# A change to a kernel

A Trainium2 kernel in Tile. Each change is traced through the code before it is run; then its result is given, and at the end why.

## The inputs

The reference program's inputs, by name, type and shape:

~~~text
x: float32 [64, 1024, 14, 14]
L0_conv_w1: float32 [256, 1024, 1, 1]
L0_conv_b1: float32 [256]
L0_conv_g1: float32 [256]
L0_conv_be1: float32 [256]
L0_conv_w2: float32 [256, 256, 3, 3]
L0_conv_b2: float32 [256]
L0_conv_g2: float32 [256]
L0_conv_be2: float32 [256]
L0_conv_w3: float32 [1024, 256, 1, 1]
L0_conv_b3: float32 [1024]
L0_conv_g3: float32 [1024]
L0_conv_be3: float32 [1024]
L0_conv_residual_scale: float32 [1]
L1_conv_w1: float32 [256, 1024, 1, 1]
L1_conv_b1: float32 [256]
L1_conv_g1: float32 [256]
L1_conv_be1: float32 [256]
L1_conv_w2: float32 [256, 256, 3, 3]
L1_conv_b2: float32 [256]
L1_conv_g2: float32 [256]
L1_conv_be2: float32 [256]
L1_conv_w3: float32 [1024, 256, 1, 1]
L1_conv_b3: float32 [1024]
L1_conv_g3: float32 [1024]
L1_conv_be3: float32 [1024]
L1_conv_residual_scale: float32 [1]
~~~

## The kernel

This version passes the check below.

~~~python
import itertools
from contextlib import ExitStack
from functools import partial
import concourse.bass as bass
import concourse.tile as tile
from concourse import masks, mybir
from concourse._compat import with_exitstack
FP = mybir.dt.float32
AF = mybir.ActivationFunctionType
ALU = mybir.AluOpType
P = 128
N, C, H, W = 64, 1024, 14, 14
HW = H * W
M = 256
CS = C // P
MS = M // P
G = 2
T = N // G
PX = G * HW
WH = W // 2
EPS = 1e-5
NPX = N * HW
CH = 2
NT = NPX // (CH * P)
NZT = 4
LAG = 14
GI = 8
NG = N // GI
GPX = GI * HW
RT, NF = 4, 6
LINE = GI * W
BUFS = dict(u=3, t=3, r=4, sums=4, diffs=2, v=2, ms=3, f=2)
PARTS = 5
FOUR = 3, 4
NKS = [4 if i in FOUR else 5 for i in range(NF)]
NK = max(NKS)
D0, D1D2, D3, D1, D2 = range(5)
D0M2, SUM, DIFF, D3M1 = range(4)
B1, G1, BE1, B2, G2, BE2 = (MS * i for i in range(6))
B3, G3, BE3 = (6 * MS + CS * i for i in range(3))
RS = 6 * MS + 3 * CS
NPAR = RS + 1
NROW = M
@with_exitstack
def bottlenecks(ctx: ExitStack, tc: tile.TileContext, x, w1s, w2s, w3s, pars, out):
    nc = tc.nc
    keep = ctx.enter_context(tc.tile_pool(name="keep", bufs=1))
    small = ctx.enter_context(tc.tile_pool(name="small", bufs=2))
    dram = ctx.enter_context(tc.tile_pool(name="dram", bufs=1, space=bass.MemoryType.DRAM))
    y_all = keep.tile([P, MS, NPX], FP, tag="y", name="y")
    y_grp = y_all.rearrange("p s (g h l) -> p s g h l", g=NG, h=H)
    mids = [dram.tile([P, CS * PX], FP, tag=f"mid{t}", name=f"mid{t}") for t in range(T)]
    us = [
        [dram.tile([P, MS, MS, NKS[i], P], FP, tag=f"u{b}_{i}", name=f"u{b}_{i}") for i in range(NF)]
        for b in range(2)
    ]
    def two(t, s):
        j = t % (GI // G)
        return y_grp[:, s, t // (GI // G), :, j * G * W : (j + 1) * G * W]
    class Psum:
        def __init__(self, scope, cycle, **bufs):
            self.pool = scope.enter_context(tc.tile_pool(name="psum", bufs=1, space=bass.MemoryType.PSUM))
            self.cycle, self.bufs = itertools.cycle(cycle), bufs
        def tile(self, n=PX, tag=None):
            tag = tag or next(self.cycle)
            return self.pool.tile([P, 512], FP, tag=tag, name=tag, bufs=self.bufs.get(tag, 1))[:, :n]
    def load_x(pool, b, t, parts=1):
        xt = pool.tile([P, CS, PX], FP, tag="x", name=f"x_{b}_{t}")
        n = CS // parts
        for i in range(parts):
            nc.sync.dma_start(
                out=xt[:, i * n : (i + 1) * n, :].rearrange("p s f -> p (s f)"),
                in_=(x[t] if b == 0 else mids[t])[:, i * n * PX : (i + 1) * n * PX],
            )
        return xt
    def load_w1(pool, b):
        w = pool.tile([P, MS, 2, CS // 2, P], FP, tag="w1", name=f"w1_{b}")
        for h in range(2):
            for o in range(MS):
                nc.scalar.dma_start(out=w[:, o, h], in_=w1s[b][:, o, h])
        return w
    def combine(pool, name, a):
        s = [pool.tile(a[0][0].shape, FP, tag=f"{name}s{i}", name=f"{name}s{i}") for i in range(4)]
        tc.keep_in_program_order(nc.vector.tensor_add(s[0], a[1][0], a[1][1]))
        nc.vector.tensor_sub(s[1], s[0], a[0][0])
        tc.keep_in_program_order(nc.vector.tensor_sub(s[2], a[0][0], a[1][0]))
        nc.vector.tensor_sub(s[3], a[0][1], s[1])
        return a, s
    def combine_w1(pool, w):
        return combine(pool, "w1", [[w[:, o, h] for h in range(2)] for o in range(MS)])
    def combine_w3(pool, w):
        n = CS // 2
        return combine(pool, "w3", [[w[:, s, o * n : (o + 1) * n] for s in range(MS)] for o in range(2)])
    def load_w3(pool, b):
        w = pool.tile([P, MS, CS, P], FP, tag="w3", name=f"w3_{b}")
        nc.sync.dma_start(out=w, in_=w3s[b])
        return w
    def matmul(*args, **kw):
        tc.keep_in_program_order(nc.tensor.matmul(*args, **kw))
    def filters(b, s, o, spare):
        first, second = spare
        w = 3 * P
        g = first[:, : 3 * w].rearrange("p (r m) -> p r m", r=3)
        even, quad = first[:, 3 * w : 4 * w], first[:, 4 * w : 5 * w]
        nc.sync.dma_start(out=g, in_=w2s[b][:, s, o])
        tc.keep_in_program_order(nc.vector.tensor_add(even, g[:, 0], g[:, 2]))
        nc.scalar.activation(even, even, AF.Copy, scale=-1.0 / 6)
        tc.keep_in_program_order(
            nc.vector.scalar_tensor_tensor(quad, g[:, 2], 4.0, g[:, 0], ALU.mult, ALU.add)
        )
        nc.scalar.activation(quad, quad, AF.Copy, scale=1.0 / 24)
        n = NK * P
        rest = first[:, 5 * w + n :]
        bases = {1: (even, -1.0 / 6), 2: (even, 1.0 / 6), 3: (quad, 1.0 / 12), 4: (quad, -1.0 / 12)}
        for i in range(NF):
            u = second[:, (i - 1) * n :] if i in bases else first[:, 3 * w :][:, (2 * w if i == 0 else 0) :]
            u = u[:, : NKS[i] * P].rearrange("p (k m) -> p k m", k=NKS[i])
            row, by = g[:, 0 if i == 0 else 2], 0.25 if i == 0 else 1.0
            if i in bases:
                base, by = bases[i]
                row = rest[:, :w] if i in FOUR else u[:, 0:3, :].rearrange("p k m -> p (k m)")
                nc.vector.scalar_tensor_tensor(row, g[:, 1], by, base, ALU.mult, ALU.add)
                by = 1.0
            if i in FOUR:
                r0, r1, r2 = (row[:, k * P : (k + 1) * P] for k in range(3))
                ends = rest[:, w : w + P]
                nc.vector.tensor_add(ends, r0, r2)
                nc.vector.tensor_add(u[:, SUM], ends, r1)
                nc.vector.tensor_sub(u[:, DIFF], ends, r1)
                nc.scalar.activation(u[:, SUM : DIFF + 1], u[:, SUM : DIFF + 1], AF.Copy, scale=0.5 * by)
                nc.scalar.activation(u[:, D0M2], r0, AF.Copy, scale=-by)
                nc.scalar.activation(u[:, D3M1], r2, AF.Copy, scale=by)
            else:
                if i not in bases:
                    nc.scalar.activation(u[:, 0:3, :].rearrange("p k m -> p (k m)"), row, AF.Copy, scale=by)
                nc.vector.tensor_sub(
                    u[:, D1 : D2 + 1], u[:, D0 : D3 + 1 : D3 - D0], u[:, D1D2 : D1D2 + 1].to_broadcast([P, 2, P])
                )
            nc.gpsimd.dma_start(out=us[b][i][:, s, o], in_=u)
    class Seven:
        def bank(self, tag):
            return self.psum.tile(self.n, self.prefix + tag)
        def p1(self):
            self.y = self.bank("y")
            yield from self.product(self.y, self.a[0][0], self.b[0][0], True)
            self.after1()
        def p2(self):
            self.x = self.bank("x")
            yield from self.product(self.x, self.a[0][1], self.b[1][0], True)
            self.after2()
        def p3(self):
            yield from self.product(self.p, self.s[3], self.b[1][1], False)
            self.after3()
        def p4(self):
            yield from self.product(self.y, self.a[1][1], self.t4, False)
            self.after4()
        def p5(self):
            self.p = self.bank("p")
            yield from self.product(self.p, self.s[0], self.t1, True)
            self.after5()
        def p6(self):
            yield from self.product(self.y, self.s[1], self.t2, False)
            self.after6()
        def p7(self):
            yield from self.product(self.y, self.s[2], self.t3, False)
            self.after7()
    def stream(items):
        before = None
        for now in items:
            yield from now.p1()
            if before is not None:
                yield from before.p3()
                yield from before.p4()
            yield from now.p6()
            if before is not None:
                before.end()
            yield from now.p2()
            yield from now.p5()
            yield from now.p7()
            before = now
        yield from before.p3()
        yield from before.p4()
        before.end()
    def act(*args, **kw):
        tc.keep_in_program_order(nc.scalar.activation(*args, **kw))
    class Conv1(Seven):
        prefix = "a"
        def __init__(self, psum, pool, xs, ts, w1, par, stats):
            self.psum, self.pool, self.ts, self.par, self.stats = psum, pool, ts, par, stats
            self.a, self.s = w1
            self.n = n = len(xs) * PX // 2
            px = [slice(0, n)] * 2 if len(xs) == 2 else [slice(0, n), slice(n, 2 * n)]
            self.b = [
                [xt[:, h * CS // 2 : (h + 1) * CS // 2, p] for xt, p in zip((xs[0], xs[-1]), px)] for h in range(2)
            ]
        def sum(self, i):
            return self.pool.tile([P, CS // 2, self.n], FP, tag=f"at{i}", name=f"at{i}")
        def product(self, bank, w, b, start):
            n = CS // 2
            for i in range(n):
                matmul(bank, w[:, i, :], b[:, i, :], start=start and i == 0, stop=i == n - 1, skip_group_check=True)
                yield
        def saved(self, tag):
            v = self.pool.tile([P, self.n], FP, tag=tag, name=tag)
            act(v, self.y, AF.Copy)
            return v
        def end(self):
            if self.ts[-1] == T - 1 - len(self.ts):
                summarize(self.stats, T // 2 - 1, T - len(self.ts), PX)
        def result(self, o, i, bank, more=None):
            bias = self.par[:, B1 + o : B1 + o + 1]
            if len(self.ts) == 2:
                y = whole = two(self.ts[i], o)
            else:
                whole = two(self.ts[0], o)
                y = whole[:, i * H // 2 : (i + 1) * H // 2]
            ps, more = (v and v.rearrange("p (h l) -> p h l", l=G * W) for v in (bank, more))
            if more is None:
                act(y, ps, AF.Identity, bias=bias)
            else:
                nc.vector.scalar_tensor_tensor(y, ps, bias, more, ALU.add, ALU.add)
            if len(self.ts) == 2 or o != i:
                nc.vector.bn_stats(self.stats[:, o, self.ts[i % len(self.ts)], :], whole)
        def after1(self):
            self.u1 = self.saved("au1")
            self.t1, self.t2, self.t3 = (self.sum(i) for i in range(1, 4))
            nc.vector.tensor_sub(self.t3, self.b[1][1], self.b[0][1])
            nc.vector.tensor_add(self.t2, self.t3, self.b[0][0])
            nc.vector.tensor_sub(self.t1, self.b[0][1], self.b[0][0])
        def after2(self):
            self.result(0, 0, self.x, self.u1)
        def after3(self):
            self.result(0, 1, self.p, self.u2)
        def after4(self):
            self.result(1, 0, self.y)
        def after5(self):
            pass
        def after6(self):
            self.u2 = self.saved("au2")
            self.t4 = self.sum(4)
            nc.vector.tensor_sub(self.t4, self.b[1][0], self.t2)
        def after7(self):
            self.result(1, 1, self.p, self.saved("au3"))
    class Conv3(Seven):
        prefix = "c"
        def __init__(self, psum, pool, xt, q, ys, sums, w3, aff, to):
            self.psum, self.pool, self.xt, self.n = psum, pool, xt, PX // 2
            self.o, self.to = (q, q + CS // 2), to
            (a, s), (self.scale, self.shift) = w3, aff
            self.a, self.s = [[w[:, q] for w in row] for row in a], [w[:, q] for w in s]
            self.b, (self.t1, self.t2, self.t3, self.t4) = ys, sums
            self.u12 = pool.tile([P, PX], FP, tag="cu12", name="cu12", bufs=2)
        def product(self, bank, w, b, start):
            matmul(
                bank.rearrange("p (h l) -> p h l", l=G * W), w, b, start=start, stop=True, skip_group_check=True
            )
            yield
        def saved(self, v, row):
            o = self.o[row]
            act(v, self.y, AF.Identity, scale=self.scale[:, o : o + 1])
            return v
        def part(self, row, i):
            return self.xt[:, self.o[row], i * self.n : (i + 1) * self.n]
        def add(self, row, i, bank):
            o, v = self.o[row], self.part(row, i)
            nc.vector.scalar_tensor_tensor(v, bank, self.scale[:, o : o + 1], v, ALU.mult, ALU.add)
        def relu(self, row):
            o = self.o[row]
            v = self.xt[:, o, :]
            act(v, v, AF.Relu, bias=self.shift[:, o : o + 1])
        def after1(self):
            self.saved(self.u12[:, : self.n], 0)
        def after6(self):
            self.saved(self.u12[:, self.n :], 0)
        def after2(self):
            self.add(0, 0, self.x)
        def after5(self):
            self.add(1, 1, self.p)
        def after7(self):
            u3 = self.saved(self.pool.tile([P, self.n], FP, tag="cu3", name="cu3", bufs=2), 1)
            nc.gpsimd.tensor_add(self.part(1, 1), self.part(1, 1), u3)
        def after3(self):
            self.add(0, 1, self.p)
            v = self.xt[:, self.o[0], :]
            nc.gpsimd.tensor_add(v, v, self.u12)
        def after4(self):
            self.add(1, 0, self.y)
        def end(self):
            for row in range(2):
                self.relu(row)
            if self.to is not None:
                nc.scalar.dma_start(out=self.to, in_=self.xt.rearrange("p s f -> p (s f)"))
    def plain_conv1(psum, t, xt, a, par, stats):
        banks = [psum.tile() for o in range(MS)]
        for h in range(2):
            for o, ps in enumerate(banks):
                for s in range(CS // 2):
                    matmul(ps, a[o][h][:, s], xt[:, h * CS // 2 + s], start=h + s == 0, stop=h + s == CS // 2)
        for o, ps in enumerate(banks):
            y = two(t, o)
            nc.scalar.activation(
                y, ps.rearrange("p (h l) -> p h l", h=H), AF.Identity, bias=par[:, B1 + o : B1 + o + 1]
            )
            nc.vector.bn_stats(stats[:, o, t, :], y)
    def norm(s, y, aff):
        scale, shift = aff
        nc.scalar.activation(y, y, AF.Relu, bias=shift[:, s : s + 1], scale=scale[:, s : s + 1])
    def norm_vector(s, y, aff):
        scale, shift = aff
        nc.vector.tensor_scalar(y, y, scale[:, s : s + 1], shift[:, s : s + 1], ALU.mult, ALU.add)
        nc.vector.tensor_scalar(y, y, 0.0, None, ALU.max)
    def conv2(psum, pool, b, par, aff, stats):
        pairs = [(g, p) for g in range(NG) for p in ((1, 2), (3, 4), (NF - 1, 0))]
        full = RT - 1
        moments = small.tile([P, MS, 2, NG - 2], FP, tag="moments", name="moments")
        center = small.tile([P, MS], FP, tag="center", name="center")
        first_stats = pool.tile([P, MS, PARTS, nc.vector.BN_STATS_DIM], FP, tag="first_stats", name="first_stats")
        idle = pool.tile([P, GPX], FP, tag="idle", name="idle")
        def rows(g, s, k, first, end):
            return y_grp[:, s, g, 4 * first + k - 1 : 4 * end + k - 4 : 4, :]
        def new(tag):
            return pool.tile([P, MS, RT, LINE], FP, tag=tag, name=tag, bufs=BUFS.get(tag, 1))
        def last(to, g, k, by, s=slice(0, MS)):
            nc.scalar.activation(to[:, s, RT - 1, :], y_grp[:, s, g, 4 * (RT - 1) + k - 1, :], AF.Copy, scale=by)
        def stt(to, a, by, c):
            nc.vector.scalar_tensor_tensor(to, a, by, c, ALU.mult, ALU.add)
        def combine(g, pair, between=None):
            ra, rb = new("r"), new("r")
            made = []
            def ready(i, r):
                lines = (full if i in (3, 4) else RT) * GI
                r = r.rearrange("p s r (i w) -> p s (r i) w", i=GI)[:, :, :lines]
                def half(tag):
                    v = pool.tile([P, MS, RT * GI, WH], FP, tag=tag, name=tag, bufs=BUFS[tag])
                    return v[:, :, :lines]
                sums, diffs = half("sums"), None
                nc.vector.tensor_add(sums, r[:, :, :, WH:], r[:, :, :, :WH])
                if i in FOUR:
                    diffs = half("diffs")
                    nc.vector.tensor_sub(diffs, r[:, :, :, :WH], r[:, :, :, WH:])
                    v = pool.tile([P, MS, RT * GI, W], FP, tag="v", name="v", bufs=BUFS["v"])[:, :, :lines]
                    for s in range(MS):
                        q = r[:, s].rearrange("p l (q c) -> p l q c", q=2)
                        nc.vector.tensor_sub(
                            v[:, s, :, 1 : W - 1].rearrange("p l (q c) -> p l q c", q=2),
                            q[:, :, :, 1:], q[:, :, :, : WH - 1],
                        )
                    nc.scalar.activation(v[:, :, :, 0], r[:, :, :, 0], AF.Copy)
                    nc.scalar.activation(v[:, :, :, W - 1], r[:, :, :, W - 1], AF.Copy, scale=-1.0)
                    r = v
                u = pool.tile([P, MS * MS * NK * P], FP, tag="u", name="u", bufs=BUFS["u"])
                u = u[:, : MS * MS * NKS[i] * P].rearrange("p (s o k m) -> p s o k m", s=MS, o=MS, m=P)
                nc.sync.dma_start(out=u, in_=us[b][i])
                made.append((i, lines, r, sums, diffs, u))
            both = slice(0, MS)
            if pair[0] == 1:
                t1, t2 = new("t"), new("t")
                slots = [both] if between is None else [slice(s, s + 1) for s in range(MS)]
                for part in slots:
                    if part.start:
                        between()
                    last(t1, g, 2, -3.0, part)
                    last(t2, g, 1, -3.0, part)
                    for s in range(part.start, part.stop):
                        stt(t1[:, s, :full], rows(g, s, 2, 0, full), -4.0, rows(g, s, 4, 0, full))
                        stt(t2[:, s, :full], rows(g, s, 1, 0, full), -4.0, rows(g, s, 3, 0, full))
                    nc.vector.tensor_add(ra[:, part], t1[:, part], t2[:, part])
                ready(1, ra)
                nc.vector.tensor_sub(rb, t1, t2)
                ready(2, rb)
            elif pair[0] == 3:
                t3, t4 = (new("t")[:, :, :full] for i in range(2))
                for t, k in ((t3, 4), (t4, 3)):
                    ins = nc.vector.tensor_sub(t, rows(g, both, k, 0, full), rows(g, both, k - 2, 0, full))
                    if g == 0:
                        tc.keep_in_program_order(ins)
                stt(ra[:, :, :full], t4, 2.0, t3)
                ready(3, ra)
                stt(rb[:, :, :full], t4, -2.0, t3)
                ready(4, rb)
            else:
                last(ra, g, 2, -4.0)
                last(rb, g, 1, -1.0)
                for s in range(MS):
                    stt(rb[:, s, :full], rows(g, s, 3, 0, full), -5.0, rows(g, s, 5, 0, full))
                    stt(ra[:, s, :full], rows(g, s, 2, 0, full), -5.0, rows(g, s, 4, 0, full))
                for s in range(MS):
                    stt(rb[:, s, :full], rows(g, s, 1, 0, full), 4.0, rb[:, s, :full])
                ready(NF - 1, rb)
                for s in range(MS):
                    stt(ra[:, s, 1:], rows(g, s, 0, 1, RT), 4.0, ra[:, s, 1:])
                ready(0, ra)
            return made
        def products(made, first):
            done = []
            for i, lines, r, sums, diffs, u in made:
                n = lines * WH
                four = i in FOUR
                def bank():
                    return psum.tile(2 * RT * GI * WH).rearrange("p (o n) -> p o n", o=MS)
                less = bank() if four else None
                m = bank()
                eos = [bank() for o in range(MS)]
                def shared(to, k, v, o, s):
                    nc.tensor.matmul(
                        to[:, o, :n], u[:, s, o, k], v[:, s].rearrange("p l c -> p (l c)"),
                        start=(s == 0), stop=(s == MS - 1),
                    )
                def columns(o, s, part):
                    odd, even = (eos[o][:, q, :n].rearrange("p (l c) -> p l c", c=WH) for q in range(2))
                    if four:
                        to, k, v = ((odd, D3M1, r[:, s, :, WH:]), (even, D0M2, r[:, s, :, :WH]))[part]
                        nc.tensor.matmul(to, u[:, s, o, k], v, start=(s == 0), stop=(s == MS - 1))
                        return
                    to, k, v = (
                        (odd, D1, r[:, s, :, WH:]),
                        (odd[:, :, : WH - 1], D3, r[:, s, :, WH + 1 :]),
                        (even, D2, r[:, s, :, :WH]),
                        (even[:, :, 1:], D0, r[:, s, :, : WH - 1]),
                    )[part]
                    start = s == 0 and part % 2 == 0
                    stop = s == MS - 1 and part % 2 == 1
                    if by_slot:
                        start, stop = s + part == 0, s == MS - 1 and part == 3
                    nc.tensor.matmul(to, u[:, s, o, k], v, start=start, stop=stop, skip_group_check=by_slot)
                by_slot = first and not done
                each = list(itertools.product(range(MS), range(MS)))
                if four:
                    for to, k, v in ((less, DIFF, diffs), (m, SUM, sums)):
                        for o, s in each:
                            shared(to, k, v, o, s)
                    for o in range(MS):
                        for part in range(2):
                            for s in range(MS):
                                columns(o, s, part)
                elif by_slot:
                    for s, o in each:
                        for part in range(4):
                            columns(o, s, part)
                    for o, s in each:
                        shared(m, D1D2, sums, o, s)
                else:
                    for o in range(MS):
                        for s in range(MS):
                            shared(m, D1D2, sums, o, s)
                        for part in range(4):
                            for s in range(MS):
                                columns(o, s, part)
                ms = pool.tile([P, MS, RT * GI * WH], FP, tag="ms", name="ms", bufs=BUFS["ms"])
                if i == 1:
                    for o in range(MS):
                        nc.scalar.activation(
                            ms[:, o, :n], m[:, o, :n], AF.Identity, bias=par[:, B2 + o : B2 + o + 1]
                        )
                else:
                    nc.scalar.activation(ms[:, :, :n], (less if four else m)[:, :, :n], AF.Copy)
                done.append((four, lines, m, ms, eos))
            return done
        def halves(f, lines):
            return f.rearrange("p o r (i q c) -> p o q (r i) c", i=GI, q=2)[:, :, :, :lines]
        def shared_part(item, f):
            four, lines, m, ms, eos = item
            if four:
                a, l = (v[:, :, : lines * WH].rearrange("p o (l c) -> p o l c", c=WH) for v in (m, ms))
                for q, op in enumerate((ALU.subtract, ALU.add)):
                    nc.vector.tensor_tensor(halves(f, lines)[:, :, q], a, l, op)
        def column(item, f, o):
            four, lines, m, ms, eos = item
            n = lines * WH
            to = more = halves(f, lines)[:, o]
            if not four:
                more = ms[:, o, None, :n].to_broadcast([P, 2, n]).rearrange("p q (l c) -> p q l c", c=WH)
            nc.vector.tensor_tensor(to, eos[o][:, :, :n].rearrange("p q (l c) -> p q l c", c=WH), more, ALU.add)
        def finish(g, pair, done, acc):
            fa, fb = new("f"), new("f")
            out_rows = [y_grp[:, :, g, k::4, :] for k in range(4)]
            to = {0: first_stats, NG - 1: stats[:, :, 1:]}.get(g)
            def stat(o, k, lines):
                if to is not None:
                    nc.vector.bn_stats(to[:, o, k, :], lines[:, o])
            if pair[0] in (1, 3):
                for item, f in zip(done, (fa, fb)):
                    shared_part(item, f)
                    for o in range(MS):
                        column(item, f, o)
            if pair[0] == 1:
                acc = new("fa"), new("fb")
                nc.vector.tensor_add(acc[0], fa, fb)
                nc.vector.tensor_sub(acc[1], fa, fb)
            elif pair[0] == 3:
                a, d = (v[:, :, :full] for v in acc)
                fa, fb = (v[:, :, :full] for v in (fa, fb))
                c, e = (new(tag)[:, :, :full] for tag in ("fc", "fd"))
                nc.vector.tensor_add(c, fa, fb)
                nc.vector.tensor_sub(e, fa, fb)
                for o in range(MS):
                    stt(out_rows[1][:, o, :full], e[:, o], 2.0, d[:, o])
                    stt(out_rows[2][:, o], c[:, o], 4.0, a[:, o])
                nc.vector.tensor_add(a, a, c)
                stt(d, e, 8.0, d)
                for o in range(MS):
                    stat(o, 1, out_rows[1][:, :, :full])
                    stat(o, 2, out_rows[2])
            else:
                a, d = acc
                end = y_grp[:, :, g, H - 1]
                shared_part(done[0], fa)
                for o in range(MS):
                    column(done[0], fa, o)
                    nc.vector.tensor_add(out_rows[3][:, o], d[:, o, :full], fa[:, o, :full])
                    stat(o, 3, out_rows[3])
                nc.vector.tensor_add(end, d[:, :, full], fa[:, :, full])
                for o in range(MS):
                    stat(o, 4, end)
                if g == NG - 1:
                    merge()
                for o in range(MS):
                    column(done[1], fb, o)
                    nc.vector.tensor_add(out_rows[0][:, o], a[:, o], fb[:, o])
                    stat(o, 0, out_rows[0])
                if g == 0:
                    begin()
            return acc
        def entry(half, count, mean, var):
            to = stats[:, :, 0, 3 * half : 3 * half + 3]
            nc.vector.memset(to[:, :, 0], float(count))
            nc.vector.tensor_copy(to[:, :, 1], mean)
            nc.vector.tensor_scalar(to[:, :, 2], var, float(count), None, ALU.mult)
        def begin():
            mv = small.tile([P, MS, nc.vector.BN_AGGR_DIM], FP, tag="mv_first", name="mv_first")
            for o in range(MS):
                nc.vector.bn_aggr(mv[:, o, :], first_stats[:, o].rearrange("p t f -> p (t f)"))
            nc.vector.tensor_scalar(center, mv[:, :, 0], -1.0, None, ALU.mult)
            entry(0, GPX, mv[:, :, 0], mv[:, :, 1])
        def moment(g, o, k):
            nc.scalar.activation(
                idle, y_all[:, o, g * GPX : (g + 1) * GPX], (AF.Identity, AF.Square)[k], bias=center[:, o : o + 1],
                accum_out=moments[:, o, k, g - 1 : g],
            )
        def merge():
            n = GPX * (NG - 2)
            m = small.tile([P, MS, 2], FP, tag="m12", name="m12")
            for o in range(MS):
                nc.vector.tensor_reduce(m[:, o], moments[:, o], mybir.AxisListType.X, ALU.add)
            nc.vector.tensor_scalar(m, m, 1.0 / n, None, ALU.mult)
            var = small.tile([P, MS], FP, tag="m12var", name="m12var")
            nc.vector.tensor_mul(var, m[:, :, 0], m[:, :, 0])
            nc.vector.tensor_sub(var, m[:, :, 1], var)
            nc.vector.tensor_sub(m[:, :, 0], m[:, :, 0], center)
            entry(1, n, m[:, :, 0], var)
        half = 8
        norm(0, y_grp[:, 0, 0], aff)
        norm_vector(1, y_grp[:, 1, 0, :half], aff)
        ahead = combine(*pairs[0], lambda: norm(1, y_grp[:, 1, 0, half:], aff))
        acc = None
        for k, (g, pair) in enumerate(pairs):
            if pair[0] == 1 and g + 1 < NG:
                for s in range(MS):
                    norm(s, y_grp[:, s, g + 1], aff)
            now, ahead = ahead, combine(*pairs[k + 1]) if k + 1 < len(pairs) else None
            acc = finish(g, pair, products(now, k == 0), acc)
            if g > 1 and pair[0] in (1, 3):
                for i in range(2):
                    moment(g - 1, (1, 3).index(pair[0]), i)
    def conv3(psum, t, o, w3):
        ps = psum.tile()
        for s in range(MS):
            matmul(
                ps.rearrange("p (h l) -> p h l", h=H), w3[:, s, o, :], two(t, s), start=(s == 0), stop=(s == MS - 1)
            )
        return ps
    def gram(psum, pool, aff, crow, beside):
        g0, g1 = psum.tile(M + 1, "cp"), psum.tile(P + 1, "ap")
        zts = [pool.tile([P, CH, M + 1], FP, tag=f"zt{i}", name=f"zt{i}") for i in range(NZT)]
        for zt in zts:
            nc.gpsimd.memset(zt[:, :, M:], 1.0)
        normed = 0
        def products(k, zt):
            for c in range(CH):
                first, last = k == 0 and c == 0, k == NT - 1 and c == CH - 1
                nc.tensor.matmul(g0, zt[:, c, 0:P], zt[:, c, :], start=first, stop=last)
                nc.tensor.matmul(g1, zt[:, c, P:M], zt[:, c, P:], start=first, stop=last)
        before = None
        for k in range(NT):
            while normed < NG and normed * GPX < (k + 3) * CH * P:
                px = [normed * GPX, (normed + 1) * GPX]
                if normed == 0:
                    px.insert(1, CH * P)
                for a, b in zip(px, px[1:]):
                    for s in range(MS):
                        norm(s, y_all[:, s, a:b], aff)
                normed += 1
            tp = psum.tile(CH * M)
            for c in range(CH):
                px = slice((k * CH + c) * P, (k * CH + c + 1) * P)
                for s in range(MS):
                    nc.tensor.transpose(tp[:, (c * MS + s) * P : (c * MS + s + 1) * P], y_all[:, s, px], ident)
            zt = zts[k % NZT]
            nc.vector.tensor_tensor(
                zt[:, :, :M], tp.rearrange("p (c m) -> p c m", c=CH),
                crow[:, None, :].to_broadcast([P, CH, M]), ALU.subtract,
            )
            if before is not None:
                products(*before)
            if k in beside:
                beside[k]()
            before = k, zt
        products(*before)
        return g0, g1
    def conv3_stats(psum, one, pool, grams, w3, ccol, mv):
        g0p, g1p = grams
        g0 = one.tile([P, M + 1], FP, tag="g0", name="g0")
        g1 = one.tile([P, P + 1], FP, tag="g1", name="g1")
        off = one.tile([P, P], FP, tag="goff", name="goff")
        nc.vector.tensor_scalar(g0, g0p, 1.0 / NPX, None, ALU.mult)
        nc.scalar.activation(g1, g1p, AF.Copy, scale=1.0 / NPX)
        nc.vector.tensor_scalar(off, g0[:, P:M], 2.0, None, ALU.mult)
        m = one.tile([P, MS, 2], FP, tag="zmean", name="zmean")
        for s, d in ((0, g0[:, M:]), (1, g1[:, P:])):
            nc.vector.tensor_copy(m[:, s, 1:2], d)
            nc.vector.tensor_add(m[:, s, 0:1], d, ccol[:, s : s + 1])
        quad = psum.tile(3 * CS, "ax").rearrange("p (o k) -> p o k", k=3)
        ones = one.tile([P, 1], FP, tag="ones", name="ones")
        nc.vector.memset(ones, 1.0)
        half = CS // 2
        q = pool.tile([P, MS, C], FP, tag="x", name="q")
        for h in range(2):
            cols = slice(h * half, (h + 1) * half)
            t0, t1 = psum.tile(half * P), psum.tile(half * P)
            matmul(t0, g0[:, 0:P], w3[:, 0, cols, :], start=True, stop=True)
            matmul(t1, off, w3[:, 0, cols, :], start=True, stop=False)
            matmul(t1, g1[:, 0:P], w3[:, 1, cols, :], start=False, stop=True)
            qs = [q[:, s, h * half * P : (h + 1) * half * P] for s in range(MS)]
            for s, t in ((0, t0), (1, t1)):
                nc.vector.tensor_mul(qs[s], t, w3[:, s, cols, :].rearrange("p o c -> p (o c)"))
            nc.vector.tensor_add(qs[0], qs[0], qs[1])
        for o in range(CS):
            for s in range(MS):
                matmul(quad[:, o, 0:2], w3[:, s, o, :], m[:, s, :], start=(s == 0), stop=(s == MS - 1))
        for o in range(CS):
            matmul(quad[:, o, 2:3], q[:, 0, o * P : (o + 1) * P], ones, start=True, stop=True)
        r = small.tile([P, CS, 3], FP, tag="quad", name="quad")
        nc.vector.tensor_copy(r, quad)
        nc.vector.tensor_copy(mv[:, :, 0], r[:, :, 0])
        sq = small.tile([P, CS], FP, tag="sq", name="sq")
        nc.vector.tensor_mul(sq, r[:, :, 1], r[:, :, 1])
        nc.vector.tensor_sub(mv[:, :, 1], r[:, :, 2], sq)
    def residual(psum, pool, b, t, w3, aff, made=()):
        scale, shift = aff
        xt = load_x(pool, b, t)
        to = mids[t] if b == 0 else out[t]
        step = 2 if b == 1 and t == T - 1 else CS
        for o in range(CS):
            ps = made[o] if o < len(made) else conv3(psum, t, o, w3)
            v = xt[:, o, :]
            nc.vector.scalar_tensor_tensor(v, ps, scale[:, o : o + 1], v, ALU.mult, ALU.add)
            nc.scalar.activation(v, v, AF.Relu, bias=shift[:, o : o + 1])
            if (o + 1) % step == 0:
                queue = nc.gpsimd if step == CS else nc.sync
                queue.dma_start(
                    out=to[:, (o + 1 - step) * PX : (o + 1) * PX],
                    in_=xt[:, o + 1 - step : o + 1, :].rearrange("p s f -> p (s f)"),
                )
        return xt
    def fused(psum, pool, xpool, first, w1, w3, aff, par, stats):
        xs = [first, load_x(xpool, 0, 1)]
        def last_convs():
            for t in range(1, T):
                if t + 1 < T:
                    xs.append(load_x(xpool, 0, t + 1))
                ys = [[two(t, s)[:, i * H // 2 : (i + 1) * H // 2] for i in range(2)] for s in range(MS)]
                sums = []
                for i in range(4):
                    v = pool.tile([P, PX // 2], FP, tag=f"ct{i}", name=f"ct{i}", bufs=2 if i > 1 else 1)
                    sums.append(v.rearrange("p (h l) -> p h l", l=G * W))
                t1, t2, t3, t4 = sums
                nc.vector.tensor_sub(t3, ys[1][1], ys[0][1])
                nc.vector.tensor_add(t2, t3, ys[0][0])
                nc.vector.tensor_sub(t1, ys[0][1], ys[0][0])
                nc.vector.tensor_sub(t4, ys[1][0], t2)
                for q in range(CS // 2):
                    yield Conv3(psum, pool, xs[t], q, ys, sums, w3, aff, mids[t] if q == CS // 2 - 1 else None)
        def first_convs():
            for t in range(T):
                yield Conv1(psum, pool, xs[t : t + 1], (t,), w1, par, stats)
        a, c = stream(first_convs()), stream(last_convs())
        for i in range(LAG):
            next(c)
        while True:
            more = next(a, "end"), next(c, "end")
            if more == ("end", "end"):
                break
    def stats_tile(n, name):
        return keep.tile([P, n, T, nc.vector.BN_STATS_DIM], FP, tag=f"stats{n}", name=name)
    def summarize(stats, half, end, count):
        n = stats.shape[1]
        mv = small.tile([P, n, 2, nc.vector.BN_AGGR_DIM], FP, tag=f"part{n}", name="part")
        bounds = 0, half, end
        for o in range(n):
            for h in range(2):
                nc.vector.bn_aggr(
                    mv[:, o, h, :], stats[:, o, bounds[h] : bounds[h + 1], :].rearrange("p t f -> p (t f)")
                )
        for h in range(2):
            to, c = stats[:, :, end - 1, 3 * h : 3 * h + 3], float(count * (bounds[h + 1] - bounds[h]))
            nc.vector.memset(to[:, :, 0:1], c)
            nc.vector.tensor_copy(to[:, :, 1:2], mv[:, :, h, 0:1])
            nc.vector.tensor_scalar(to[:, :, 2:3], mv[:, :, h, 1:2], c, None, ALU.mult)
    def aggregate(stats, first):
        n = stats.shape[1]
        mv = small.tile([P, n, nc.vector.BN_AGGR_DIM], FP, tag=f"mv{n}", name="mv")
        for o in range(n):
            nc.vector.bn_aggr(mv[:, o, :], stats[:, o, first:, :].rearrange("p t f -> p (t f)"))
        return mv
    def affine(mv, n, par, g, be, conv_bias=None):
        def tl(name):
            return small.tile([P, n], FP, tag=f"{name}{n}", name=name)
        v, sd, r, q = tl("v"), tl("sd"), tl("r"), tl("q")
        nc.scalar.activation(sd, mv[:, :, 1], AF.Sqrt, bias=eps)
        nc.vector.tensor_scalar(v, mv[:, :, 1], EPS, None, ALU.add)
        nc.vector.reciprocal(r, sd)
        nc.vector.tensor_mul(q, r, v)
        nc.vector.scalar_tensor_tensor(q, q, -0.5, r, ALU.mult, ALU.mult)
        nc.vector.scalar_tensor_tensor(r, q, 1.5, r, ALU.add, ALU.mult)
        scale, shift = tl("scale"), tl("shift")
        nc.vector.tensor_mul(scale, r, par[:, g : g + n])
        if conv_bias is None:
            off = mv[:, :, 0]
        else:
            off = tl("off")
            bias = par[:, conv_bias : conv_bias + n]
            nc.vector.tensor_add(off, mv[:, :, 0], bias)
            nc.vector.tensor_sub(off, off, bias)
        nc.vector.scalar_tensor_tensor(shift, off, -1.0, scale, ALU.mult, ALU.mult)
        nc.vector.tensor_add(shift, shift, par[:, be : be + n])
        return scale, shift
    def softplus(par):
        a = par[:, RS : RS + 1]
        def tl(name):
            return small.tile([P, 1], FP, tag=name, name=name)
        u, w, l, d, z = tl("u"), tl("w"), tl("l"), tl("d"), tl("z")
        nc.vector.tensor_scalar(u, a, -1.0, None, ALU.mult)
        nc.vector.tensor_tensor(u, u, a, ALU.min)
        nc.scalar.activation(u, u, AF.Exp)
        nc.vector.tensor_scalar(w, u, 1.0, None, ALU.add)
        nc.scalar.activation(l, w, AF.Ln)
        nc.vector.tensor_scalar(d, w, 1.0, None, ALU.subtract)
        nc.vector.tensor_scalar(z, d, 0.0, None, ALU.is_equal)
        nc.vector.tensor_add(d, d, z)
        nc.vector.reciprocal(d, d)
        nc.vector.tensor_mul(l, l, d)
        nc.vector.tensor_add(l, l, z)
        nc.vector.tensor_mul(l, l, u)
        sp = tl("sp")
        nc.vector.tensor_scalar(sp, a, 0.0, None, ALU.max)
        nc.vector.tensor_add(sp, sp, l)
        return sp
    ident = keep.tile([P, P], FP, tag="ident", name="ident")
    eps = keep.tile([P, 1], FP, tag="eps", name="eps")
    nc.vector.memset(eps, EPS)
    par = []
    stats1 = stats_tile(MS, "stats1_0")
    with tc.tile_pool(name="first", bufs=1) as one, tc.tile_pool(
        name="first_x", bufs=4
    ) as xpool, ExitStack() as scope:
        psum = Psum(scope, ["ps"], ps=4, ay=2)
        w1 = load_w1(one, 0)
        pair = [load_x(xpool, 0, t, 4 if t == 0 else 2) for t in range(2)]
        for b in range(2):
            p = keep.tile([P, NPAR], FP, tag=f"par{b}", name=f"par{b}")
            nc.scalar.dma_start(out=p, in_=pars[b][:, :NPAR])
            par.append(p)
        masks.make_identity(nc, ident)
        w1 = combine_w1(one, w1)
        for t, xt in enumerate(pair):
            plain_conv1(psum, t, xt, w1[0], par[0], stats1)
        def items():
            for t in range(2, T, 2):
                xs = [load_x(xpool, 0, t + i) for i in range(2)]
                yield Conv1(psum, one, xs, (t, t + 1), w1, par[0], stats1)
                if t % 4 == 2 and t // 4 < MS * MS:
                    piece = t // 4
                    spare = y_all[:, piece % MS, NPX // 2 :].rearrange("p (i f) -> i p f", i=2)
                    filters(0, piece // MS, piece % MS, spare)
        for _ in stream(items()):
            pass
    for b in range(2):
        pb = par[b]
        sp = softplus(pb)
        ccol = keep.tile([P, MS], FP, tag="ccol", name="ccol")
        nc.vector.tensor_scalar(ccol, pb[:, BE2 : BE2 + MS], 0.0, None, ALU.max)
        aff = affine(aggregate(stats1, T - 3 + b), MS, pb, G1, BE1)
        stats2 = keep.tile([P, MS, 1 + PARTS, nc.vector.BN_STATS_DIM], FP, tag="stats2", name=f"stats2_{b}")
        with tc.tile_pool(name=f"conv2_{b}", bufs=1) as pool, ExitStack() as scope:
            conv2(Psum(scope, ["ps"], ps=8), pool, b, pb, aff, stats2)
        with tc.tile_pool(name=f"last_{b}", bufs=1) as one, tc.tile_pool(
            name=f"last_x_{b}", bufs=4 if b == 0 else 5
        ) as xpool:
            w3 = load_w3(one, b)
            if b == 0:
                w1 = load_w1(one, b + 1)
            aff = affine(aggregate(stats2, 0), MS, pb, G2, BE2)
            with ExitStack() as scope:
                if b == 0:
                    psum = Psum(scope, ["cy", "ay", "cx", "cy", "ay"], cy=2, ay=2)
                else:
                    psum = Psum(scope, ["ps"], ps=5)
                with tc.tile_pool(name=f"gram_{b}", bufs=1) as pool:
                    crow = pool.tile([P, M], FP, tag="crow", name="crow")
                    nc.sync.dma_start(out=crow, in_=pars[b][:, NPAR:])
                    tc.keep_in_program_order(nc.vector.tensor_scalar(crow, crow, 0.0, None, ALU.max))
                    def piece(s, o):
                        spare = [xpool.tile([P, CS * PX], FP, tag="x", name="spare") for i in range(2)]
                        filters(1, s, o, spare)
                    weights = []
                    beside = {}
                    if b == 0:
                        beside = {2 + 12 * i: partial(piece, i // MS, i % MS) for i in range(MS * MS)}
                        beside[NT - 5] = lambda: weights.extend((combine_w1(one, w1), combine_w3(one, w3)))
                    grams = gram(psum, pool, aff, crow, beside)
                    made = [conv3(psum, 0, o, w3) for o in range(2)]
                    mv3 = small.tile([P, CS, nc.vector.BN_AGGR_DIM], FP, tag="mv3", name="mv3")
                    conv3_stats(psum, pool, xpool, grams, w3, ccol, mv3)
                aff = affine(mv3, CS, pb, G3, BE3, conv_bias=B3)
                for a in aff:
                    nc.vector.tensor_scalar(a, a, sp, None, ALU.mult)
                first = residual(psum, xpool, b, 0, w3, aff, made)
                if b == 1:
                    for t in range(1, T):
                        residual(psum, xpool, b, t, w3, aff)
                    return
                stats1 = stats_tile(MS, f"stats1_{b + 1}")
                with tc.tile_pool(name=f"conv1_{b + 1}", bufs=1) as pool:
                    fused(psum, pool, xpool, first, *weights, aff, par[b + 1], stats1)
def kernel(**inputs):
    import numpy as np
    import concourse.bacc as bacc
    from concourse.bass_utils import run_bass_kernel_spmd
    def packed(b):
        def get(name):
            return np.asarray(inputs[f"L{b}_conv_{name}"])
        cols = [get(n).reshape(P, MS) for n in ("b1", "g1", "be1", "b2", "g2", "be2")]
        cols += [get(n).reshape(P, CS) for n in ("b3", "g3", "be3")]
        cols.append(np.broadcast_to(get("residual_scale").reshape(1, 1), (P, 1)))
        cols.append(np.broadcast_to(get("be2").reshape(P, MS).T.reshape(1, M), (P, M)))
        w1 = get("w1").reshape(P, MS, P, CS).transpose(2, 3, 1, 0)
        w1 = w1.reshape(P, 2, CS // 2, MS, P).transpose(0, 3, 1, 2, 4)
        w2 = get("w2").reshape(P, MS, P, MS, 3, 3).transpose(2, 3, 4, 5, 1, 0)
        w2 = w2.transpose(0, 1, 4, 2, 3, 5).reshape(P, MS, MS, 3, 3 * P)
        w3 = get("w3").reshape(P, CS, P, MS).transpose(2, 3, 1, 0)
        return {f"w1_{b}": w1, f"w2_{b}": w2, f"w3_{b}": w3, f"par_{b}": np.concatenate(cols, axis=1)}
    x = np.asarray(inputs["x"]).reshape(T, G, P, CS, H, WH, 2)[..., ::-1].transpose(0, 2, 3, 4, 1, 6, 5)
    arrays = {"x": x.reshape(T, P, CS * PX), **packed(0), **packed(1)}
    arrays = {f"in_{k}": np.ascontiguousarray(v) for k, v in arrays.items()}
    nc = bacc.Bacc("TRN2", target_bir_lowering=False, num_devices=1)
    aps = {
        k: nc.dram_tensor(k, v.shape, mybir.dt.from_np(v.dtype), kind="ExternalInput").ap()
        for k, v in arrays.items()
    }
    out = nc.dram_tensor("out", (T, P, CS * PX), FP, kind="ExternalOutput").ap()
    with tile.TileContext(nc) as tc:
        bottlenecks(
            tc, aps["in_x"], *([aps[f"in_{w}_{b}"] for b in range(2)] for w in ("w1", "w2", "w3", "par")), out
        )
    r = run_bass_kernel_spmd(nc, [arrays], core_ids=[0])
    y = r.results[0]["out"].reshape(T, P, CS, H, G, 2, WH).transpose(0, 4, 1, 2, 3, 6, 5)[..., ::-1]
    return np.ascontiguousarray(y.reshape(N, C, H, W))
~~~

## The check

Each version is built for the chip and then run in the instruction-level simulator with its race detector on. The run must end, and the outputs must be finite and agree with the reference within bounds. A version can fail by a data race, a semaphore race, a deadlock, NaN or inf, wrong values, a read of memory that it has not written, or a refusal by the build. The simulator fills memory that was never written with NaN and refuses most reads of bytes that still belong to an earlier tile. Tile gives a tile its slot at its first write; tiles of one tag take their slots in the order in which the code first writes them, while other ready work may be reordered; a deadlock over slots is found when the kernel is built.

## Change 1, to the kernel above

~~~diff
--- before.py
+++ after.py
@@ -20,9 +20,11 @@
 WH = W // 2
 EPS = 1e-5
 NPX = N * HW
-CH = 2
-NT = NPX // (CH * P)
-NZT = 4
+CH0, CH = 7, 7
+QPX = (NPX - CH0 * P) // 4
+SPX = CH * P // 4
+NT = QPX // SPX
+NZT = 2
 LAG = 14
 GI = 8
 NG = N // GI
@@ -79,8 +81,11 @@
             for o in range(MS):
                 nc.scalar.dma_start(out=w[:, o, h], in_=w1s[b][:, o, h])
         return w
+    def sums_tile(pool, name):
+        return pool.tile([P, 4 * CS // 2 * P], FP, tag=f"{name}s", name=f"{name}s")
     def combine(pool, name, a):
-        s = [pool.tile(a[0][0].shape, FP, tag=f"{name}s{i}", name=f"{name}s{i}") for i in range(4)]
+        s = sums_tile(pool, name).rearrange("p (i s m) -> p i s m", i=4, m=P)
+        s = [s[:, i] for i in range(4)]
         tc.keep_in_program_order(nc.vector.tensor_add(s[0], a[1][0], a[1][1]))
         nc.vector.tensor_sub(s[1], s[0], a[0][0])
         tc.keep_in_program_order(nc.vector.tensor_sub(s[2], a[0][0], a[1][0]))
@@ -569,43 +574,59 @@
                 ps.rearrange("p (h l) -> p h l", h=H), w3[:, s, o, :], two(t, s), start=(s == 0), stop=(s == MS - 1)
             )
         return ps
-    def gram(psum, pool, aff, crow, beside):
+    def gram(psum, pool, homes, aff, crow, beside):
         g0, g1 = psum.tile(M + 1, "cp"), psum.tile(P + 1, "ap")
         zts = [pool.tile([P, CH, M + 1], FP, tag=f"zt{i}", name=f"zt{i}") for i in range(NZT)]
         for zt in zts:
             nc.gpsimd.memset(zt[:, :, M:], 1.0)
-        normed = 0
-        def products(k, zt):
-            for c in range(CH):
-                first, last = k == 0 and c == 0, k == NT - 1 and c == CH - 1
-                nc.tensor.matmul(g0, zt[:, c, 0:P], zt[:, c, :], start=first, stop=last)
-                nc.tensor.matmul(g1, zt[:, c, P:M], zt[:, c, P:], start=first, stop=last)
-        before = None
+        runs = y_all[:, :, CH0 * P :].rearrange("p s (i f) -> p s i f", i=4)
+        def products(zt, c, first, last):
+            nc.tensor.matmul(g0, zt[:, c, 0:P], zt[:, c, :], start=first, stop=last)
+            nc.tensor.matmul(g1, zt[:, c, P:M], zt[:, c, P:], start=first, stop=last)
+        def spread(k):
+            px = slice(k * SPX, (k + 1) * SPX)
+            for s in range(MS):
+                norm(s, runs[:, s, :, px], aff)
+            to = sums_tile(homes, ("w1", "w3")[k % 2])[:, : MS * 4 * SPX]
+            to = to.rearrange("p (s j f) -> p s j f", s=MS, j=4)
+            for i in range(4):
+                for j in range(4):
+                    nc.sync.dma_start(
+                        out=to[32 * i : 32 * i + 32, :, j, :], in_=runs[32 * j : 32 * j + 32, :, i, px]
+                    )
+            return to
+        def transposed(k, zd):
+            zt = zts[k % NZT]
+            nc.vector.transpose(
+                zt[:, :, :M].rearrange("p b (a c) -> p b a c", c=32),
+                zd.rearrange("p s j (b r) -> p b (s j) r", r=32),
+            )
+            nc.vector.tensor_sub(zt[:, :, :M], zt[:, :, :M], crow[:, None, :].to_broadcast([P, CH, M]))
+            return zt
+        for a, b in ((0, 2 * P), (2 * P, CH0 * P)):
+            for s in range(MS):
+                norm(s, y_all[:, s, a:b], aff)
+        moved = [spread(k) for k in range(2)]
+        zt = zts[-1]
+        for c in range(CH0):
+            tp = psum.tile(M)
+            for s in range(MS):
+                nc.tensor.transpose(tp[:, s * P : (s + 1) * P], y_all[:, s, c * P : (c + 1) * P], ident)
+            nc.vector.tensor_tensor(zt[:, c, :M], tp, crow, ALU.subtract)
+            if c > 0:
+                products(zt, c - 1, c == 1, False)
+        ready = transposed(0, moved.pop(0))
+        products(zt, CH0 - 1, False, False)
         for k in range(NT):
-            while normed < NG and normed * GPX < (k + 3) * CH * P:
-                px = [normed * GPX, (normed + 1) * GPX]
-                if normed == 0:
-                    px.insert(1, CH * P)
-                for a, b in zip(px, px[1:]):
-                    for s in range(MS):
-                        norm(s, y_all[:, s, a:b], aff)
-                normed += 1
-            tp = psum.tile(CH * M)
-            for c in range(CH):
-                px = slice((k * CH + c) * P, (k * CH + c + 1) * P)
-                for s in range(MS):
-                    nc.tensor.transpose(tp[:, (c * MS + s) * P : (c * MS + s + 1) * P], y_all[:, s, px], ident)
-            zt = zts[k % NZT]
-            nc.vector.tensor_tensor(
-                zt[:, :, :M], tp.rearrange("p (c m) -> p c m", c=CH),
-                crow[:, None, :].to_broadcast([P, CH, M]), ALU.subtract,
-            )
-            if before is not None:
-                products(*before)
             if k in beside:
                 beside[k]()
-            before = k, zt
-        products(*before)
+            zt = ready
+            if k + 1 < NT:
+                ready = transposed(k + 1, moved.pop(0))
+                if k + 2 < NT:
+                    moved.append(spread(k + 2))
+            for c in range(CH):
+                products(zt, c, False, k == NT - 1 and c == CH - 1)
         return g0, g1
     def conv3_stats(psum, one, pool, grams, w3, ccol, mv):
         g0p, g1p = grams
@@ -802,7 +823,7 @@
             aff = affine(aggregate(stats2, 0), MS, pb, G2, BE2)
             with ExitStack() as scope:
                 if b == 0:
-                    psum = Psum(scope, ["cy", "ay", "cx", "cy", "ay"], cy=2, ay=2)
+                    psum = Psum(scope, ["cy", "ay"], cy=2, ay=2)
                 else:
                     psum = Psum(scope, ["ps"], ps=5)
                 with tc.tile_pool(name=f"gram_{b}", bufs=1) as pool:
@@ -815,9 +836,9 @@
                     weights = []
                     beside = {}
                     if b == 0:
-                        beside = {2 + 12 * i: partial(piece, i // MS, i % MS) for i in range(MS * MS)}
-                        beside[NT - 5] = lambda: weights.extend((combine_w1(one, w1), combine_w3(one, w3)))
-                    grams = gram(psum, pool, aff, crow, beside)
+                        beside = {1 + 3 * i: partial(piece, i // MS, i % MS) for i in range(MS * MS)}
+                        beside[NT - 1] = lambda: weights.extend((combine_w1(one, w1), combine_w3(one, w3)))
+                    grams = gram(psum, pool, one, aff, crow, beside)
                     made = [conv3(psum, 0, o, w3) for o in range(2)]
                     mv3 = small.tile([P, CS, nc.vector.BN_AGGR_DIM], FP, tag="mv3", name="mv3")
                     conv3_stats(psum, pool, xpool, grams, w3, ccol, mv3)
~~~

### Trace

1. The hunks in order.
 - Constants: CH0 = CH = 7, QPX = (12544-896)/4 = 2912, SPX = 224, NT = 13, NZT = 2.
 - `sums_tile`: one [P, 2048] fp32 tile (8192 B), tag `w1s` or `w3s`. `combine` slices it in four instead of taking four tags.
 - `gram`: a `homes` argument, a `runs` view, 16 SBUF-to-SBUF DMAs per `spread`, a vector 32x32 transpose in `transposed`, and a prologue of 7 chunks still transposed on TensorE.
 - PSUM cycle for b = 0: `["cy", "ay"]`, two slots each.
 - `beside`: trips 1, 4, 7, 10 for the pieces, trip 12 for the combines; `one` is passed as `homes`.

2. Coverage. The prologue norms 0..256 and 256..896. `runs` holds four runs of 2912 from pixel 896. Trips 0..12 take px 0..224, a middle trip 6 takes 1344..1568, and trip 12 takes 2688..2912. So 896 + 13*4*224 = 12544 = NPX, each pixel normed once and summed once. The divisor 1/NPX stays right.

3. `combine` shapes. The view "p (i s m)" with i=4, m=128 gives s=4, and each `s[:, i]` is [P, 4, 128]. `w[:, o, h]` is [P, 4, 128], and the w3 slice `o * n : (o + 1) * n` with n=4 is the same. Conv1's `w[:, i, :]` and Conv3's `w[:, q]` still select [P, 128]. The four users' element ranges are disjoint, as before.

4. Does the DMA fill all that the transpose reads? `to` is [P, 2, 4, 224], 1792 of 2048 elements. For i, j in 0..3 the destination is partitions 32i..32i+31, all s, slot j: 16 blocks cover 128 partitions by 4 slots. The source `runs[32 * j : 32 * j + 32, :, i, px]` is [32, 2, 224], the same shape. Both take partitions from dim 0 only, which the Trainium skill's SBUF page requires. The unwritten tail, 1792..2047, is never read. No NaN source here.

5. Does the block transpose put channels in the right columns? In: "p s j (b r) -> p b (s j) r" is [P, 7, 8, 32]; s steps 896 = 4*224, so (s j) merges with step 224. Out is [P, 7, 8, 32] with b step 257. DVE transposes 32x32 blocks independently, as the Trainium skill's VectorE page states. Then out[32i+r, b, a, c] = to[32i+c, s, j, 32b+r] with a = 4s+j, that is channel partition 32j+c of half s at run i, pixel 32b+r. Column 32a+c = 128s + (32j+c), exactly the order of the TensorE path's `tp[:, s * P : (s + 1) * P]` and of `crow`. All rows are distinct pixels, and pixel order does not matter in the sum. Both operands are in SBUF with three free dims and equal dtype. Whether the builder takes fp32 here is not stated by the Trainium skill; no printed line refuses it.

6. The ones column. `nc.gpsimd.memset(zt[:, :, M:], 1.0)` writes column 256 of all 7 chunks. The transpose and subtraction touch only `:M`, so it survives for both `zts`.

7. Is a `zts` buffer overwritten early? The prologue uses zts[1], and `transposed(0)` writes zts[0]. `products(zt, CH0 - 1, ...)` is traced before trip 0's `transposed(1)` rewrites zts[1]. Trip 1 writes zts[0] by `transposed(2)`, traced after trip 0's products. Trip 11 writes zts[0] for 12, after trip 10's reads of it. Each rewrite follows its readers in trace order, so the tracked WAR dependency holds it.

8. Accumulation flags. c == 1 calls `products(zt, 0, True, False)`; all later calls pass False; only k = 12, c = 6 has stop. g0 is in bank `cp` and g1 in `ap`, so neither start clears the other's bits. tp takes other banks.

9. Could the slots of `w1s`/`w3s` (one each) block? Spreads 0 and 1 take them. At trip 0, spread(2) wants `w1s`, whose reader `transposed(0)` is already traced. Trip 10 makes spread(12) in `w1s`, and trip 11 reads it. At trip 12 combine_w1 takes `w1s`, free after that read; combine_w3 takes `w3s`, last used by spread 11 and read at trip 10. The transposes are outside the `keep_in_program_order` chain and wait only on DMAs, which wait on ACT norms. No cycle is found. The pieces each use two of four `x` slots; piece 2 at trip 7 waits for piece 0's gpsimd stores, which do not depend on any later spread.

10. PSUM for b = 0: cy 2, ay 2, cx, cp, ap, ax = 8 banks. Prologue tiles 0..6 alternate; `made` takes 7 (ay) and 8 (cy) and holds them. conv3_stats takes 9 ay, 10 cy, then 11 ay and 12 cy, each reusing the slot freed by its `tensor_mul` of h = 0. One slot per tag is enough. Residual's o = 2 and 3 reuse those of h = 1, and o = 4 waits for made[0], read by residual's o = 0. For b = 1: ps 5, cp, ap, ax = 8.

11. Space for b = 1, which newly holds both sums tiles. y 100352; five x of 12544 = 62720; w3 8192 and sums 16384. The gram pool padded to 32 B: zt 2*7200 = 14400, crow 1024, g0 1056, g1 544, goff 512, zmean 32, ones 32 = 17600. keep: ident 512, eps 32, par 320, ccol 32, stats 1536 = 2432. small: moments 96, quad 96, mv3 64, and 26 tags of 32 B = 832, together 1088, times 2 = 2176. Sum = 209856 against about 208 KiB: about 3,000 B spare. For b = 0 the sum is less: x 50176 and `one` 32768 give 205504. Both fit.

12. Ordering of the moves. Spread reads `runs` after the norm of the same px in place; transposed reads all 16 blocks. The DMAs themselves finish in no set order, and Tile's recorded RAW edges to each of them are what the transpose waits on. `made` and residual read y only after every norm has been traced, and no later write to y competes with the DMA reads except the next conv1, ordered by WAR.

13. Weighing. No fault was found. The riskiest access is the vector transpose reading sixteen DMA blocks and writing zt at step 257. Steps 4 and 5 close coverage and column order through `to[32 * i : 32 * i + 32, :, j, :]` and "p b (s j) r". What remains is build acceptance of that instruction and the margin of about 3,000 B. The forecast is a pass.

Verdict before the run: it passes the check (chance of passing: 82 in 100).

### Result

The version passed the check.

## Why change 1 passed

A near version deadlocked:

~~~text
DeadlockException: Deadlock detected!
Tile cx_4104 (needed by I-4106, InstMatmult from kernel.py::104) is waiting for a slot of tag 'cx' (without tag= or offset=, a tile's tag is its name) of pool 'psum' (bufs=1); all of that tag's slots are held by cx_4073.
Tile x_0_3_4329 (needed by I-4330, InstDMACopy from kernel.py::73) is waiting for a slot of tag 'x' of pool 'last_x_0' (bufs=4); all of that tag's slots are held by q_4094, x_0_0_4162, x_0_1_4203, x_0_2_4205.
If the tiles on a line above must be live at the same time, raise bufs= for their tag or give some of them another tag.
  line 882, in kernel: with tile.TileContext(nc) as tc:
~~~

From that version to this one:

~~~diff
--- before.py
+++ after.py
@@ -824,5 +824,5 @@
             with ExitStack() as scope:
                 if b == 0:
-                    psum = Psum(scope, ["cy", "ay", "cx", "cy", "ay"], cy=2, ay=2)
+                    psum = Psum(scope, ["cy", "ay"], cy=2, ay=2)
                 else:
                     psum = Psum(scope, ["ps"], ps=5)
~~~

The easiest break was PSUM slot rotation. `psum.tile(M)` now runs 7 times before `made`, where the old kernel ran NT = 12544/256 = 49 trips.

In the near version's five-entry cycle, tiles 7 and 8 (`made`) are `cx` and `cy`. `conv3_stats` then draws `ay`, `cy`, `ay`, `cx`. Its last draw, the second `t1`, needs the only `cx` slot. This is `cx_4104`, numbered after `q_4094` and before `x_0_0_4162`. Its holder `cx_4073` is numbered before `q_4094`, and the last `cx` draw before `q` is `made[0]`. That tile is released by the read in `residual`, which needs `aff` from `mv3`, which needs `t1`. The blocked `x_0_3_4329` line is likely a consequence.

`psum = Psum(scope, ["cy", "ay"], cy=2, ay=2)` keeps it right: `made` holds one `ay` and one `cy`, and the four later draws alternate over the other slot of each, freed by `tensor_mul`. `cx` stays for `Conv3`.

The old kernel was protected by its count: 49 mod 5 = 4 gave `made` `ay` and `cy`, then `ay`, `cx`, `cy`, `ay`.

The rule comes from the code and the message: a tile whose reader depends on a later tile must not hold that tile's only slot.

The trace in hindsight. The forecast was right. Step 10 decided it: its draws 7 to 12 recount correctly, and it traces one free slot per tag. It did not test the removed cycle.

Step 9 has false words: the transposes "wait only on DMAs". From `transposed(1)` on they also wait for earlier products to finish reading the `zts` tile, as step 7 itself says. No cycle follows, since those products are traced earlier.

Step 11 recounts to 209856, 205504 and a spare of about 3,000 B for the gram phase. Its words that the sum for b = 0 is less leave out the `conv1_1` pool, which replaces the gram pool during `fused`: padded to 32 B it takes 24480 B, so b = 0 peaks at 212384 with about 450 B spare. The change leaves that peak as it was. The result settles two doubts: the build accepts the fp32 vector transpose at step 257, and the space fits. Step 5 left that acceptance open, having no stated rule. Behaviour on a chip is not run.

To carry over. When a change alters how many tiles are drawn from a cycled list of PSUM tags, recount which tag each long-held tile lands on, and check that no tile needed before its release draws a tag with no other slot.
